# A change to a kernel

A Trainium2 kernel in raw Bass. Each change is traced through the code before it is run; then its result is given, and at the end why.

## The inputs

The reference program's inputs, by name, type and shape:

~~~text
x: float32 [32, 512, 512]
ctx_1024: float32 [32, 512, 512]
L0_xattn_Wq: float32 [512, 512]
L0_xattn_bq: float32 [512]
L0_xattn_Wk: float32 [512, 512]
L0_xattn_bk: float32 [512]
L0_xattn_Wv: float32 [512, 512]
L0_xattn_bv: float32 [512]
L0_ffn_W: float32 [512, 512]
L0_ffn_b: float32 [512]
L0_ffn_lora_down: float32 [4, 100]
L0_ffn_lora_up: float32 [50, 4]
L0_ffn_down_aux: float32 [100, 512]
L0_ffn_up_aux: float32 [512, 50]
~~~

## The kernel

This version passes the check below. Lines that stand in the diff are not repeated here, as marked.

~~~python
from contextlib import ExitStack
import concourse.bass as bass
from concourse import mybir
from concourse.alu_op_type import AluOpType as ALU
F32 = mybir.dt.float32
F32R = mybir.dt.float32r
ACT = mybir.ActivationFunctionType
AX_X = mybir.AxisListType.X
P = 128
EPS = 1e-5
def xattn_ffn_kernel(nc, x, ctxT, wq, wk, wvT, wT, bq, bk, bv, b_ffn,
                     lora_downT, lora_upT, down_aux, up_auxT, out):
    B, S, D = x.shape
    NT = D // P
    assert S == D == NT * P and B % 2 == 0 and B >= 4
    DDIM, RANK = lora_downT.shape
    UDIM = up_auxT.shape[0]
    DMA = 16
    with ExitStack() as stack:
        def sb(name, shape, dt=F32):
            return stack.enter_context(nc.sbuf_tensor(name, shape, dt))
        def pair(name, shape):
            return sb(name + "_hi", shape, F32R), sb(name + "_lo", shape, F32R)
        def bank(name):
            return stack.enter_context(nc.psum_tensor(name, [P, 512], F32))
        def sem(name):
            return stack.enter_context(nc.semaphore(name))
        m_hi, m_lo = pair("m", [P, NT, D])
        wv_hi, wv_lo = pair("wv", [P, NT, D])
        wf_hi, wf_lo = pair("wf", [P, NT, D])
        ctx_hi, ctx_lo = pair("ctx", [P, NT, S])
        xnT_hi, xnT_lo = pair("xnT", [P, NT, S])
        gT_hi, gT_lo = pair("gT", [P, NT, S])
        v_hi, v_lo = pair("v", [P, NT, D])
        rowT_hi, rowT_lo = pair("rowT", [P, NT, NT, P])
        x_sb = sb("x_sb", [P, 2, NT, D])
        ctx_raw = sb("ctx_raw", [P, NT, S])
        xn = sb("xn", [P, NT, D])
        row = sb("row", [P, NT, D])
        y_sb = sb("y_sb", [P, 2, D])
# ... lines 41 to 52 stand in the diff
        bq_col = sb("bq_col", [P, NT])
        bk_col = sb("bk_col", [P, NT])
        bv_rows = sb("bv_rows", [P, D])
        b_rows = sb("b_rows", [P, D])
        u_rows = sb("u_rows", [P, D])
        g_bias = sb("g_bias", [P, NT])
        bqbk = sb("bqbk", [P, 1])
        ident = sb("ident", [P, P])
        zeros = sb("zeros", [P, P])
        minus_half = sb("minus_half", [P, 1])
        stats = sb("stats", [P, NT, 6])
        mean_var = sb("mean_var", [P, NT, 2])
        var_eps = sb("var_eps", [P, NT])
        rstd = sb("rstd", [P, NT])
        stats1 = sb("stats1", [P, NT, 6])
        mean_var1 = sb("mean_var1", [P, NT, 2])
        var_eps1 = sb("var_eps1", [P, NT])
        rstd1 = sb("rstd1", [P, NT])
        q_dot_bk = sb("q_dot_bk", [P, 2, NT])
        top = sb("top", [P, NT])
        top_r = sb("top_r", [P, NT])
        shift = sb("shift", [P, NT])
        row_sum = sb("row_sum", [P, NT])
        inv_sum = sb("inv_sum", [P, NT])
        bank_gv = [bank("bank_gv0"), bank("bank_gv1")]
        bank_s = [bank("bank_s0"), bank("bank_s1")]
        bank_af = [bank("bank_af0"), bank("bank_af1")]
        bank_t = [bank("bank_t0"), bank("bank_t1")]
        wqk_in = sem("wqk_in")
# ... lines 82 to 87 stand in the diff
        half_set = sem("half_set")
        bk_spread = sem("bk_spread")
        m_done = sem("m_done")
        m_hi_set = sem("m_hi_set")
        m_lo_set = sem("m_lo_set")
        vec_done = sem("vec_done")
        vec_set = sem("vec_set")
        t_done = sem("t_done")
        t_set = sem("t_set")
        wf_done = sem("wf_done")
        wf_sum = sem("wf_sum")
        wf_hi_set = sem("wf_hi_set")
        wf_lo_set = sem("wf_lo_set")
        wv_hi_set = sem("wv_hi_set")
        wv_lo_set = sem("wv_lo_set")
        ctx_in = sem("ctx_in")
        x_in = [sem(f"x_in{j}") for j in range(NT)]
        y_out = [sem(f"y_out{k}") for k in range(2)]
        g_done = sem("g_done")
        s_done = sem("s_done")
        v_done = sem("v_done")
        a_done = sem("a_done")
        f_done = sem("f_done")
        xnT_done = sem("xnT_done")
        pT_done = sem("pT_done")
        xn1T_done = sem("xn1T_done")
        g_hi_set, g_lo_set = sem("g_hi_set"), sem("g_lo_set")
        v_hi_set, v_lo_set = sem("v_hi_set"), sem("v_lo_set")
        xnT_hi_set, xnT_lo_set = sem("xnT_hi_set"), sem("xnT_lo_set")
        pT_hi_set, pT_lo_set = sem("pT_hi_set"), sem("pT_lo_set")
        xn1T_hi_set, xn1T_lo_set = sem("xn1T_hi_set"), sem("xn1T_lo_set")
        ctx_hi_set, ctx_lo_set = sem("ctx_hi_set"), sem("ctx_lo_set")
        stats_set = sem("stats_set")
        mean_set = sem("mean_set")
        stats_seen = sem("stats_seen")
        eps_set = sem("eps_set")
        rstd_set = sem("rstd_set")
        xn_set = sem("xn_set")
        q_dot_set = sem("q_dot_set")
        xbv_set = sem("xbv_set")
        top_set = sem("top_set")
        top_r_set = sem("top_r_set")
        shift_set = sem("shift_set")
        p_set = sem("p_set")
        inv_set = sem("inv_set")
        x1_set = sem("x1_set")
        stats1_set = sem("stats1_set")
        mean1_set = sem("mean1_set")
        eps1_set = sem("eps1_set")
        rstd1_set = sem("rstd1_set")
        xn1_set = sem("xn1_set")
        x1b_set = sem("x1b_set")
        y_set = sem("y_set")
        def count(b, j):
            return b * NT + (j + 1)
        def tile(j):
            return slice(j * P, (j + 1) * P)
        def full(t):
            return t.bitcast(F32)
        def spread(bank_):
            return bank_[:, :].rearrange("p (c q) -> p c q", c=NT)
        def every_batch(engine, step):
            step(0, 0, first=True)
            with engine.Fori(0, B // 2 - 1) as t:
# ... lines 152 to 180 stand in the diff
                    sp.wait_ge(m_done, NT)
                    sp.wait_ge(vec_done, 1)
                for j in range(NT):
                    if not first:
                        sp.wait_ge(y_set, count(b - 1, j))
                        sp.dma_start(out[b - 1, tile(j), :], y_sb[:, j % 2, :]).then_inc(y_out[j % 2], DMA)
                    if not last:
                        sp.dma_start(x_sb[:, 1 - odd, j, :], x[b + 1, tile(j), :]).then_inc(x_in[j], DMA)
                if not last:
                    sp.wait_ge(ctx_lo_set, count(b, NT - 1))
                    sp.dma_start(ctx_raw[:, :, :], ctxT[b + 1].rearrange("(c p) s -> p c s", p=P)
                                 ).then_inc(ctx_in, DMA)
            every_batch(sp, step)
            for j in range(NT):
                sp.wait_ge(y_set, count(B - 1, j))
                sp.dma_start(out[B - 1, tile(j), :], y_sb[:, j % 2, :]).then_inc(y_out[j % 2], DMA)
            for k in range(2):
# ... lines 198 to 205 stand in the diff
            def hi_of_ctx(b, j):
# ... lines 207 to 223 stand in the diff
                    act.wait_ge(g_done, count(b, j))
                    act.activation(gT_hi[:, j, :], bank_gv[j % 2][:, :], ACT.Identity,
                                   bias=g_bias[:, j:j + 1]).then_inc(g_hi_set, 1)
                def hi_of_x1(j):
# ... lines 228 to 233 stand in the diff
                    hi_of_x1(0)
                    hi_of_x1(1)
                hi_of_g(2)
                if not first:
# ... lines 238 to 260 stand in the diff
                act.activation(rowT_hi[:, j, :, :], spread(bank_t[j % 2]), ACT.Identity).then_inc(xn1T_hi_set, 1)
        @block.gpsimd
        def _(pool):
            pool.memset(ident[:, :], 0.0).then_inc(ident_set, 1)
            pool.wait_ge(ident_set, 1)
            pool.affine_select(out=ident[:, :], in_=ident[:, :], compare_op=ALU.not_equal, fill=1.0, base=0,
                               pattern=[[-1, P]], channel_multiplier=1).then_inc(ident_set, 1)
            pool.memset(minus_half[:, :], -0.5).then_inc(half_set, 1)
            pool.wait_ge(half_set, 1)
            def rstd_of_x(b, j):
                pool.wait_ge(eps_set, count(b, j))
                pool.tensor_tensor(rstd[:, j:j + 1], var_eps[:, j:j + 1], minus_half[:, :], ALU.pow
                                   ).then_inc(rstd_set, 1)
            def add_bv(b, odd, j):
                pool.wait_ge(xn_set, count(b, j))
                pool.tensor_tensor(x_sb[:, odd, j, :], x_sb[:, odd, j, :], bv_rows[:, :], ALU.add
                                   ).then_inc(xbv_set, 1)
            def rows_of_x(b, odd):
                for j in range(NT):
                    rstd_of_x(b, j)
                    if j:
                        add_bv(b, odd, j - 1)
                add_bv(b, odd, NT - 1)
            pool.wait_ge(bias_in, 2 * DMA)
            rows_of_x(0, 0)
            def step(half, odd, first=False, last=False):
                b = half * 2 + odd
                def rstd_of_x1(j):
                    pool.wait_ge(eps1_set, count(b, j))
                    pool.tensor_tensor(rstd1[:, j:j + 1], var_eps1[:, j:j + 1], minus_half[:, :], ALU.pow
                                       ).then_inc(rstd1_set, 1)
                def add_b(j):
                    pool.wait_ge(xn1_set, count(b, j))
                    pool.tensor_tensor(x_sb[:, odd, j, :], x_sb[:, odd, j, :], b_rows[:, :], ALU.add
                                       ).then_inc(x1b_set, 1)
                for j in range(NT):
                    pool.wait_ge(ctx_hi_set, count(b, j))
                    pool.tensor_tensor(ctx_lo[:, j, :], ctx_raw[:, j, :], full(ctx_hi[:, j, :]), ALU.subtract
                                       ).then_inc(ctx_lo_set, 1)
                if not last:
                    rows_of_x(b + 1, 1 - odd)
                for j in range(NT):
                    rstd_of_x1(j)
                    if j:
                        add_b(j - 1)
                add_b(NT - 1)
            every_batch(pool, step)
        @block.vector
        def _(dve):
            dve.memset(zeros[:, :], 0.0).then_inc(zeros_set, 1)
# ... lines 311 to 320 stand in the diff
                dve.wait_ge(written, value)
                dve.sem_inc(stats_seen, 1)
            def stats_of_x(b, odd, j):
                dve.wait_ge(x_in[j], (b + 1) * DMA)
                dve.bn_stats(stats[:, j, :], x_sb[:, odd, j, :]).then_inc(stats_set, 1)
                aggregation_waits(stats_set, count(b, j))
                dve.bn_aggr(mean_var[:, j, :], stats[:, j, :]).then_inc(mean_set, 1)
                dve.wait_ge(mean_set, count(b, j))
                dve.tensor_scalar(var_eps[:, j:j + 1], mean_var[:, j, 1:2], EPS, None, ALU.add
                                  ).then_inc(eps_set, 1)
            def norm_of_x(b, odd, j):
                dve.wait_ge(rstd_set, count(b, j))
                dve.tensor_scalar(xn[:, j, :], x_sb[:, odd, j, :], mean_var[:, j, 0:1], rstd[:, j:j + 1],
                                  ALU.subtract, ALU.mult).then_inc(xn_set, 1)
            def q_dot_bk_of_x(b, odd, j):
                dve.wait_ge(xn_set, count(b, j))
                if j:
                    dve.wait_ge(q_dot_set, count(b, j - 1))
                elif not (isinstance(b, int) and b == 0):
                    dve.wait_ge(q_dot_set, count(b - 1, NT - 1))
                dve.tensor_tensor_reduce(dots[:, :], xn[:, j, :], u_rows[:, :], 1.0, bqbk[:, :], ALU.mult,
                                         ALU.add, q_dot_bk[:, odd, j:j + 1]).then_inc(q_dot_set, 1)
            def lo_of_x(b, j):
                dve.wait_ge(xnT_hi_set, count(b, j))
                lo_of(xnT_lo[:, :, tile(j)], spread(bank_t[1]), xnT_hi[:, :, tile(j)], xnT_lo_set)
            for j in range(NT):
                stats_of_x(0, 0, j)
# ... lines 348 to 379 stand in the diff
                    dve.wait_ge(g_hi_set, count(b, j))
                    dve.scalar_tensor_tensor(gT_lo[:, j, :], bank_gv[j % 2][:, :], g_bias[:, j:j + 1],
                                             full(gT_hi[:, j, :]), ALU.add, ALU.subtract
                                             ).then_inc(g_lo_set, 1)
# ... lines 384 to 404 stand in the diff
                    dve.wait_ge(q_dot_set, count(b, j))
                    dve.tensor_tensor(top_r[:, j:j + 1], top[:, j:j + 1], q_dot_bk[:, odd, j:j + 1], ALU.add
                                      ).then_inc(top_r_set, 1)
# ... lines 408 to 430 stand in the diff
                                             x_sb[:, odd, j, :], ALU.mult, ALU.add).then_inc(x1_set, 1)
                    dve.wait_ge(x1_set, count(b, j))
                    dve.bn_stats(stats1[:, j, :], x_sb[:, odd, j, :]).then_inc(stats1_set, 1)
                    aggregation_waits(stats1_set, count(b, j))
                    dve.bn_aggr(mean_var1[:, j, :], stats1[:, j, :]).then_inc(mean1_set, 1)
                    dve.wait_ge(mean1_set, count(b, j))
                    dve.tensor_scalar(var_eps1[:, j:j + 1], mean_var1[:, j, 1:2], EPS, None, ALU.add
                                      ).then_inc(eps1_set, 1)
# ... lines 439 to 445 stand in the diff
                dve.tensor_tensor(y_sb[:, j % 2, :], bank_af[j % 2][:, :], x_sb[:, odd, j, :], ALU.add
                                  ).then_inc(y_set, 1)
            every_batch(dve, step)
            for j in range(NT):
# ... lines 450 to 456 stand in the diff
                for c in range(NT):
                    (l_hi, l_lo), (r_hi, r_lo) = left(c), right(c)
                    pe.matmul(bank_[:, :], l_hi, r_hi, start=(c == 0), stop=False)
                    pe.matmul(bank_[:, :], l_hi, r_lo, start=False, stop=False)
                    last = pe.matmul(bank_[:, :], l_lo, r_hi, start=False, stop=(c == NT - 1))
                last.then_inc(done, 1)
            def transposes(bank_, source, done):
# ... lines 464 to 478 stand in the diff
                    pe.wait_ge(xnT_lo_set, count(b, j - 1))
                transposes(bank_t[1], xn[:, j, :], xnT_done)
            def transpose_x1(b, j):
                pe.wait_ge(xn1_set, count(b, j))
                transposes(bank_t[j % 2], row[:, j, :], xn1T_done)
            def ffn(b, j):
# ... lines 485 to 512 stand in the diff
                    if j >= 2:
# ... lines 514 to 519 stand in the diff
                            lambda c: (xnT_hi[:, c, :], xnT_lo[:, c, :]), g_done)
                def x1T(j):
                    if first:
                        return
                    if j == 0:
                        pe.wait_ge(pT_lo_set, count(b - 1, NT - 1))
                    elif j == 1:
                        pe.wait_ge(xnT_lo_set, count(b, NT - 1))
                    else:
                        pe.wait_ge(xn1T_lo_set, count(b - 1, j - 2))
                    transpose_x1(b - 1, j)
                g(0)
                g(1)
                x1T(0)
                x1T(1)
                g(2)
                x1T(2)
                x1T(3)
                g(3)
                if not first:
                    for j in range(NT):
                        if j < 2:
                            pe.wait_ge(x1_set, count(b - 1, j + 2))
# ... lines 543 to 561 stand in the diff
                        pe.wait_ge(pT_lo_set, count(b, j - 1))
                    elif not first:
# ... lines 564 to 577 stand in the diff
                    elif not first:
# ... lines 579 to 584 stand in the diff
                    pe.wait_ge(pT_lo_set, count(B - 1, NT - 1))
                elif j >= 2:
                    pe.wait_ge(xn1T_lo_set, count(B - 1, j - 2))
                transpose_x1(B - 1, j)
            for j in range(NT):
                pe.wait_ge(*((x1_set, count(B - 1, j + 2)) if j < 2 else (y_set, count(B - 1, j - 2))))
                ffn(B - 1, j)
_OUT = (32, 512, 512)
def kernel(x, ctx_1024, L0_xattn_Wq, L0_xattn_bq, L0_xattn_Wk, L0_xattn_bk, L0_xattn_Wv, L0_xattn_bv,
           L0_ffn_W, L0_ffn_b, L0_ffn_lora_down, L0_ffn_lora_up, L0_ffn_down_aux, L0_ffn_up_aux):
    import numpy as np
    import concourse.bacc as bacc
    from concourse.bass_utils import run_bass_kernel_spmd
    def column(v):
        return np.asarray(v).reshape(-1, P).T
    def rows(v):
        return np.broadcast_to(np.asarray(v), (P, v.shape[0]))
    def transposed(w):
        return np.swapaxes(np.asarray(w), -1, -2)
    layouts = {
        "x": x,
        "ctxT": transposed(ctx_1024),
        "wq": L0_xattn_Wq,
        "wk": L0_xattn_Wk,
        "wvT": transposed(L0_xattn_Wv),
        "wT": transposed(L0_ffn_W),
        "bq": column(L0_xattn_bq),
        "bk": column(L0_xattn_bk),
        "bv": rows(L0_xattn_bv),
        "b_ffn": rows(L0_ffn_b),
        "lora_downT": transposed(L0_ffn_lora_down),
        "lora_upT": transposed(L0_ffn_lora_up),
        "down_aux": L0_ffn_down_aux,
        "up_auxT": transposed(L0_ffn_up_aux),
    }
    nc = bacc.Bacc("TRN2", target_bir_lowering=False, num_devices=1)
    arrays, args = {}, []
    for name, value in layouts.items():
        a = np.ascontiguousarray(value)
        arrays[f"in_{name}"] = a
        args.append(nc.dram_tensor(f"in_{name}", a.shape, mybir.dt.from_np(a.dtype), kind="ExternalInput").ap())
    args.append(nc.dram_tensor("out_0", _OUT, F32, kind="ExternalOutput").ap())
    xattn_ffn_kernel(nc, *args)
    r = run_bass_kernel_spmd(nc, [arrays], core_ids=[0])
    return r.results[0]["out_0"]
~~~

## The check

Each version is built for the chip and then run in the instruction-level simulator with its race detector on. The run must end, and the outputs must be finite and agree with the reference within bounds. A version can fail by a data race, a semaphore race, a deadlock, NaN or inf, wrong values, a read of memory that it has not written, or a refusal by the build. The simulator fills memory that was never written with NaN and refuses most reads of bytes that still belong to an earlier tile.

## Change 1, to the kernel above

~~~diff
--- before.py
+++ after.py
@@ -41,12 +41,12 @@
         dots = sb("dots", [P, D])
         wk_raw = sb("wk_raw", [P, NT, D])
         wq_raw = x_sb[:, 1, :, :]
-        wvT_raw = ctx_raw
+        wvT_raw = sb("wvT_raw", [P, NT, D])
         wfT_raw = row
         down_sb = sb("down_sb", [DDIM, D])
         up_sb = sb("up_sb", [UDIM, D])
-        t1_sb = sb("t1_sb", [RANK, D])
-        t2_sb = sb("t2_sb", [UDIM, D])
+        t1_sb = y_sb[0:RANK, 0, :]
+        t2_sb = y_sb[0:UDIM, 1, :]
         ldT_sb = sb("ldT_sb", [DDIM, RANK])
         luT_sb = sb("luT_sb", [RANK, UDIM])
         bk_wide = sb("bk_wide", [P, NT, P])
@@ -82,6 +82,7 @@
         wv_in = sem("wv_in")
         zeros_set = sem("zeros_set")
         small_in = sem("small_in")
+        lora_in = sem("lora_in")
         wf_in = sem("wf_in")
         bias_in = sem("bias_in")
         ident_set = sem("ident_set")
@@ -152,29 +153,36 @@
                 step(t, 1)
                 step(t + 1, 0)
             step(B // 2 - 1, 1, last=True)
-        def v_phase(of_v, of_transposes):
-            of_v(0)
-            for j in range(1, NT):
+        def attention_order(of_v, of_scores, of_transposes, of_output):
+            for j in range(NT - 1):
                 of_v(j)
-                of_transposes(j - 1)
-            of_transposes(NT - 1)
+                of_scores(j)
+            of_v(NT - 1)
+            of_transposes(0)
+            of_scores(NT - 1)
+            of_transposes(1)
+            for j in range(NT):
+                of_output(j)
+                if j + 2 < NT:
+                    of_transposes(j + 2)
         block = stack.enter_context(nc.Block())
         @block.sync
         def _(sp):
             sp.dma_start(wq_raw, wq.rearrange("(c p) d -> p c d", p=P)).then_inc(wqk_in, DMA)
             sp.dma_start(wk_raw[:, :, :], wk.rearrange("(c p) d -> p c d", p=P)).then_inc(wqk_in, DMA)
+            for j in range(NT):
+                sp.dma_start(x_sb[:, 0, j, :], x[0, tile(j), :]).then_inc(x_in[j], DMA)
             sp.dma_start(bq_col[:, :], bq).then_inc(small_in, DMA)
             sp.dma_start(bk_col[:, :], bk).then_inc(small_in, DMA)
-            sp.dma_start(ldT_sb[:, :], lora_downT).then_inc(small_in, DMA)
-            sp.dma_start(luT_sb[:, :], lora_upT).then_inc(small_in, DMA)
-            sp.dma_start(down_sb[:, :], down_aux).then_inc(small_in, DMA)
-            sp.dma_start(up_sb[:, :], up_auxT).then_inc(small_in, DMA)
-            for j in range(NT):
-                sp.dma_start(x_sb[:, 0, j, :], x[0, tile(j), :]).then_inc(x_in[j], DMA)
+            sp.dma_start(ctx_raw[:, :, :], ctxT[0].rearrange("(c p) s -> p c s", p=P)).then_inc(ctx_in, DMA)
+            sp.dma_start(wvT_raw[:, :, :], wvT.rearrange("(c p) e -> p c e", p=P)).then_inc(wv_in, DMA)
             sp.dma_start(bv_rows[:, :], bv).then_inc(bias_in, DMA)
             sp.dma_start(b_rows[:, :], b_ffn).then_inc(bias_in, DMA)
-            sp.wait_ge(wv_lo_set, NT)
-            sp.dma_start(ctx_raw[:, :, :], ctxT[0].rearrange("(c p) s -> p c s", p=P)).then_inc(ctx_in, DMA)
+            sp.dma_start(ldT_sb[:, :], lora_downT).then_inc(lora_in, DMA)
+            sp.dma_start(luT_sb[:, :], lora_upT).then_inc(lora_in, DMA)
+            sp.dma_start(down_sb[:, :], down_aux).then_inc(lora_in, DMA)
+            sp.dma_start(up_sb[:, :], up_auxT).then_inc(lora_in, DMA)
+            sp.dma_start(wfT_raw[:, :, :], wT.rearrange("(c p) e -> p c e", p=P)).then_inc(wf_in, DMA)
             def step(half, odd, first=False, last=False):
                 b = half * 2 + odd
                 if first:
@@ -198,8 +206,6 @@
                 sp.wait_ge(y_out[k], DMA * (1 + B * NT // 2))
         @block.scalar
         def _(act):
-            act.dma_start(wvT_raw[:, :, :], wvT.rearrange("(c p) e -> p c e", p=P)).then_inc(wv_in, DMA)
-            act.dma_start(wfT_raw[:, :, :], wT.rearrange("(c p) e -> p c e", p=P)).then_inc(wf_in, DMA)
             def hi_of_x(b, j):
                 act.wait_ge(xnT_done, count(b, j))
                 act.activation(xnT_hi[:, :, tile(j)], spread(bank_t[1]), ACT.Identity).then_inc(xnT_hi_set, 1)
@@ -207,17 +213,14 @@
                 if j == 0:
                     act.wait_ge(ctx_in, (b + 1) * DMA)
                 act.activation(ctx_hi[:, j, :], ctx_raw[:, j, :], ACT.Identity).then_inc(ctx_hi_set, 1)
+            for c in range(NT):
+                act.wait_ge(m_done, c + 1)
+                act.activation(m_hi[:, c, :], bank_gv[c % 2][:, :], ACT.Identity).then_inc(m_hi_set, 1)
+                hi_of_x(0, c)
             act.wait_ge(wv_in, DMA)
             for c in range(NT):
                 act.activation(wv_hi[:, c, :], wvT_raw[:, c, :], ACT.Identity).then_inc(wv_hi_set, 1)
-            for c in range(NT):
-                act.wait_ge(m_done, c + 1)
-                act.activation(m_hi[:, c, :], bank_gv[c % 2][:, :], ACT.Identity).then_inc(m_hi_set, 1)
-            for j in range(NT):
-                hi_of_x(0, j)
-            for c in range(NT):
-                act.wait_ge(wf_sum, c + 1)
-                act.activation(wf_hi[:, c, :], wfT_raw[:, c, :], ACT.Identity).then_inc(wf_hi_set, 1)
+            act.wait_ge(vec_set, 2)
             def step(half, odd, first=False, last=False):
                 b = half * 2 + odd
                 def hi_of_g(j):
@@ -228,6 +231,22 @@
                     act.wait_ge(xn1T_done, count(b - 1, j))
                     act.activation(rowT_hi[:, j, :, :], spread(bank_t[j % 2]), ACT.Identity
                                    ).then_inc(xn1T_hi_set, 1)
+                def hi_of_v(j):
+                    act.wait_ge(v_done, count(b, j))
+                    act.activation(v_hi[:, j, :], bank_gv[j % 2][:, :], ACT.Identity).then_inc(v_hi_set, 1)
+                def probabilities(j):
+                    act.wait_ge(shift_set, count(b, j))
+                    act.activation(row[:, j, :], bank_s[j % 2][:, :], ACT.Exp, bias=shift[:, j:j + 1],
+                                   accum_out=row_sum[:, j:j + 1]).then_inc(p_set, 1)
+                def hi_of_p_and_x(j):
+                    act.wait_ge(pT_done, count(b, j))
+                    act.activation(rowT_hi[:, j, :, :], spread(bank_t[0]), ACT.Identity).then_inc(pT_hi_set, 1)
+                    if not last:
+                        hi_of_x(b + 1, j)
+                if not first:
+                    act.wait_ge(s_done, count(b - 1, NT - 1))
+                for j in range(NT):
+                    hi_of_ctx(b, j)
                 hi_of_g(0)
                 hi_of_g(1)
                 if not first:
@@ -238,23 +257,11 @@
                     hi_of_x1(2)
                     hi_of_x1(3)
                 hi_of_g(3)
-                if not first:
-                    act.wait_ge(v_done, count(b - 1, NT - 1))
-                for j in range(NT):
-                    hi_of_ctx(b, j)
-                for j in range(NT):
-                    act.wait_ge(shift_set, count(b, j))
-                    act.activation(row[:, j, :], bank_s[j % 2][:, :], ACT.Exp, bias=shift[:, j:j + 1],
-                                   accum_out=row_sum[:, j:j + 1]).then_inc(p_set, 1)
-                def hi_of_v(j):
-                    act.wait_ge(v_done, count(b, j))
-                    act.activation(v_hi[:, j, :], bank_gv[j % 2][:, :], ACT.Identity).then_inc(v_hi_set, 1)
-                def hi_of_p_and_x(j):
-                    act.wait_ge(pT_done, count(b, j))
-                    act.activation(rowT_hi[:, j, :, :], spread(bank_t[0]), ACT.Identity).then_inc(pT_hi_set, 1)
-                    if not last:
-                        hi_of_x(b + 1, j)
-                v_phase(hi_of_v, hi_of_p_and_x)
+                if first:
+                    for c in range(NT):
+                        act.wait_ge(wf_sum, c + 1)
+                        act.activation(wf_hi[:, c, :], wfT_raw[:, c, :], ACT.Identity).then_inc(wf_hi_set, 1)
+                attention_order(hi_of_v, probabilities, hi_of_p_and_x, lambda j: None)
             every_batch(act, step)
             for j in range(NT):
                 act.wait_ge(xn1T_done, count(B - 1, j))
@@ -311,10 +318,6 @@
             dve.wait_ge(zeros_set, 1)
             for k in range(2):
                 dve.sem_inc(y_out[k], DMA)
-            dve.wait_ge(small_in, 6 * DMA)
-            for c in range(NT):
-                dve.tensor_scalar(bk_wide[:, c, :], zeros[:, :], bk_col[:, c:c + 1], None, ALU.add
-                                  ).then_inc(bk_spread, 1)
             def lo_of(lo, whole, hi, done):
                 dve.tensor_tensor(lo, whole, full(hi), ALU.subtract).then_inc(done, 1)
             def aggregation_waits(written, value):
@@ -348,32 +351,36 @@
                 if j:
                     norm_of_x(0, 0, j - 1)
             norm_of_x(0, 0, NT - 1)
+            dve.wait_ge(small_in, 2 * DMA)
+            for c in range(NT):
+                dve.tensor_scalar(bk_wide[:, c, :], zeros[:, :], bk_col[:, c:c + 1], None, ALU.add
+                                  ).then_inc(bk_spread, 1)
+            for c in range(NT):
+                dve.wait_ge(m_hi_set, c + 1)
+                lo_of(m_lo[:, c, :], bank_gv[c % 2][:, :], m_hi[:, c, :], m_lo_set)
+                lo_of_x(0, c)
+            dve.wait_ge(vec_done, 1)
+            dve.tensor_copy(g_bias[:, :], bank_s[1][:, 0:NT]).then_inc(vec_set, 1)
+            dve.tensor_copy(bqbk[:, :], bank_s[1][:, NT:NT + 1]).then_inc(vec_set, 1)
+            dve.wait_ge(vec_done, 2)
+            dve.tensor_copy(u_rows[:, :], bank_s[0][:, :]).then_inc(vec_set, 1)
             for c in range(NT):
                 dve.wait_ge(wv_hi_set, c + 1)
                 lo_of(wv_lo[:, c, :], wvT_raw[:, c, :], wv_hi[:, c, :], wv_lo_set)
-            for c in range(NT):
-                dve.wait_ge(m_hi_set, c + 1)
-                lo_of(m_lo[:, c, :], bank_gv[c % 2][:, :], m_hi[:, c, :], m_lo_set)
-            for j in range(NT):
-                lo_of_x(0, j)
-            dve.wait_ge(vec_done, 1)
-            dve.tensor_copy(u_rows[:, :], bank_s[0][:, :]).then_inc(vec_set, 1)
-            dve.wait_ge(vec_done, 2)
-            dve.tensor_copy(g_bias[:, :], bank_s[1][:, 0:NT]).then_inc(vec_set, 1)
-            dve.tensor_copy(bqbk[:, :], bank_s[1][:, NT:NT + 1]).then_inc(vec_set, 1)
-            dve.wait_ge(t_done, 1)
-            dve.tensor_copy(t1_sb[:, :], bank_af[0][0:RANK, :]).then_inc(t_set, 1)
-            dve.wait_ge(t_done, 2)
-            dve.tensor_copy(t2_sb[:, :], bank_af[1][0:UDIM, :]).then_inc(t_set, 1)
-            dve.wait_ge(wf_in, DMA)
-            for c in range(NT):
-                dve.wait_ge(wf_done, c + 1)
-                dve.tensor_tensor(wfT_raw[:, c, :], bank_af[c % 2][:, :], wfT_raw[:, c, :], ALU.add
-                                  ).then_inc(wf_sum, 1)
-            for c in range(NT):
-                dve.wait_ge(wf_hi_set, c + 1)
-                lo_of(wf_lo[:, c, :], wfT_raw[:, c, :], wf_hi[:, c, :], wf_lo_set)
             dve.wait_ge(vec_set, 3)
+            def lora_and_wf():
+                dve.wait_ge(t_done, 1)
+                dve.tensor_copy(t1_sb[:, :], bank_af[0][0:RANK, :]).then_inc(t_set, 1)
+                dve.wait_ge(t_done, 2)
+                dve.tensor_copy(t2_sb[:, :], bank_af[1][0:UDIM, :]).then_inc(t_set, 1)
+                dve.wait_ge(wf_in, DMA)
+                for c in range(NT):
+                    dve.wait_ge(wf_done, c + 1)
+                    dve.tensor_tensor(wfT_raw[:, c, :], bank_af[c % 2][:, :], wfT_raw[:, c, :], ALU.add
+                                      ).then_inc(wf_sum, 1)
+                for c in range(NT):
+                    dve.wait_ge(wf_hi_set, c + 1)
+                    lo_of(wf_lo[:, c, :], wfT_raw[:, c, :], wf_hi[:, c, :], wf_lo_set)
             def step(half, odd, first=False, last=False):
                 b = half * 2 + odd
                 def lo_of_g(j):
@@ -384,21 +391,14 @@
                 def lo_of_x1(j):
                     dve.wait_ge(xn1T_hi_set, count(b - 1, j))
                     lo_of(rowT_lo[:, j, :, :], spread(bank_t[j % 2]), rowT_hi[:, j, :, :], xn1T_lo_set)
-                lo_of_g(0)
-                lo_of_g(1)
-                if not first:
-                    lo_of_x1(0)
-                    lo_of_x1(1)
-                lo_of_g(2)
-                if not first:
-                    lo_of_x1(2)
-                    lo_of_x1(3)
-                lo_of_g(3)
-                for j in range(NT):
-                    if not first:
-                        y_of(half - 1 + odd, 1 - odd, b - 1, j)
-                    q_dot_bk_of_x(b, odd, j)
-                for j in range(NT):
+                def lo_of_v(j):
+                    dve.wait_ge(v_hi_set, count(b, j))
+                    lo_of(v_lo[:, j, :], bank_gv[j % 2][:, :], v_hi[:, j, :], v_lo_set)
+                    if not last:
+                        if j:
+                            norm_of_x(b + 1, 1 - odd, j - 1)
+                        stats_of_x(b + 1, 1 - odd, j)
+                def maximum(j):
                     dve.wait_ge(s_done, count(b, j))
                     dve.tensor_reduce(top[:, j:j + 1], bank_s[j % 2][:, :], AX_X, ALU.max).then_inc(top_set, 1)
                     dve.wait_ge(top_set, count(b, j))
@@ -408,23 +408,17 @@
                     dve.wait_ge(top_r_set, count(b, j))
                     dve.tensor_tensor(shift[:, j:j + 1], q_dot_bk[:, odd, j:j + 1], top_r[:, j:j + 1],
                                       ALU.subtract).then_inc(shift_set, 1)
-                    if not last:
-                        stats_of_x(b + 1, 1 - odd, j)
-                def lo_of_v(j):
-                    if not last:
+                    if j == NT - 1 and not last:
                         norm_of_x(b + 1, 1 - odd, j)
-                    dve.wait_ge(v_hi_set, count(b, j))
-                    lo_of(v_lo[:, j, :], bank_gv[j % 2][:, :], v_hi[:, j, :], v_lo_set)
                 def lo_of_p_and_x(j):
                     dve.wait_ge(pT_hi_set, count(b, j))
                     lo_of(rowT_lo[:, j, :, :], spread(bank_t[0]), rowT_hi[:, j, :, :], pT_lo_set)
                     if not last:
                         lo_of_x(b + 1, j)
-                v_phase(lo_of_v, lo_of_p_and_x)
-                dve.wait_ge(p_set, count(b, NT - 1))
-                dve.reciprocal(inv_sum[:, :], row_sum[:, :]).then_inc(inv_set, 1)
-                dve.wait_ge(inv_set, b + 1)
-                for j in range(NT):
+                def x1_and_its_norm(j):
+                    dve.wait_ge(p_set, count(b, j))
+                    dve.reciprocal(inv_sum[:, j:j + 1], row_sum[:, j:j + 1]).then_inc(inv_set, 1)
+                    dve.wait_ge(inv_set, count(b, j))
                     dve.wait_ge(a_done, count(b, j))
                     dve.wait_ge(xbv_set, count(b, j))
                     dve.scalar_tensor_tensor(x_sb[:, odd, j, :], bank_af[j % 2][:, :], inv_sum[:, j:j + 1],
@@ -439,7 +433,24 @@
                     dve.wait_ge(rstd1_set, count(b, j))
                     dve.tensor_scalar(row[:, j, :], x_sb[:, odd, j, :], mean_var1[:, j, 0:1],
                                       rstd1[:, j:j + 1], ALU.subtract, ALU.mult).then_inc(xn1_set, 1)
-            def y_of(half, odd, b, j):
+                lo_of_g(0)
+                lo_of_g(1)
+                if not first:
+                    lo_of_x1(0)
+                    lo_of_x1(1)
+                lo_of_g(2)
+                if not first:
+                    lo_of_x1(2)
+                    lo_of_x1(3)
+                lo_of_g(3)
+                if first:
+                    lora_and_wf()
+                for j in range(NT):
+                    if not first:
+                        y_of(1 - odd, b - 1, j)
+                    q_dot_bk_of_x(b, odd, j)
+                attention_order(lo_of_v, maximum, lo_of_p_and_x, x1_and_its_norm)
+            def y_of(odd, b, j):
                 dve.wait_ge(f_done, count(b, j))
                 dve.wait_ge(x1b_set, count(b, j))
                 dve.wait_ge(y_out[j % 2], (b * 2 + (1 + j // 2)) * DMA)
@@ -450,7 +461,7 @@
                 dve.wait_ge(xn1T_hi_set, count(B - 1, j))
                 lo_of(rowT_lo[:, j, :, :], spread(bank_t[j % 2]), rowT_hi[:, j, :, :], xn1T_lo_set)
             for j in range(NT):
-                y_of(B // 2 - 1, 1, B - 1, j)
+                y_of(1, B - 1, j)
         @block.tensor
         def _(pe):
             def product(bank_, left, right, done):
@@ -464,15 +475,6 @@
                 for c in range(NT):
                     last = pe.transpose(bank_[:, tile(c)], source[:, tile(c)], ident[:, :])
                 last.then_inc(done, 1)
-            pe.wait_ge(wqk_in, 2 * DMA)
-            for c in range(NT):
-                if c >= 2:
-                    pe.wait_ge(m_lo_set, c - 1)
-                for e in range(NT):
-                    last = pe.matmul(bank_gv[c % 2][:, :], wq_raw[:, e, tile(c)], wk_raw[:, e, :],
-                                     start=(e == 0), stop=(e == NT - 1))
-                last.then_inc(m_done, 1)
-            pe.wait_ge(ident_set, 2)
             def transpose_x(b, j):
                 pe.wait_ge(xn_set, count(b, j))
                 if j:
@@ -485,28 +487,36 @@
                 pe.wait_ge(xn1T_lo_set, count(b, j))
                 product(bank_af[j % 2], lambda c: (rowT_hi[:, j, c, :], rowT_lo[:, j, c, :]),
                         lambda c: (wf_hi[:, c, :], wf_lo[:, c, :]), f_done)
-            for j in range(NT):
-                transpose_x(0, j)
+            pe.wait_ge(ident_set, 2)
+            pe.wait_ge(wqk_in, 2 * DMA)
+            for c in range(NT):
+                if c >= 2:
+                    pe.wait_ge(m_lo_set, c - 1)
+                for e in range(NT):
+                    last = pe.matmul(bank_gv[c % 2][:, :], wq_raw[:, e, tile(c)], wk_raw[:, e, :],
+                                     start=(e == 0), stop=(e == NT - 1))
+                last.then_inc(m_done, 1)
+                transpose_x(0, c)
             pe.wait_ge(bk_spread, NT)
-            for e in range(NT):
-                last = pe.matmul(bank_s[0][:, :], bk_wide[:, e, :], wq_raw[:, e, :], start=(e == 0), stop=(e == NT - 1))
-            last.then_inc(vec_done, 1)
             for c in range(NT + 1):
                 for e in range(NT):
                     left = wk_raw[:, e, tile(c)] if c < NT else bk_wide[:, e, :]
                     last = pe.matmul(bank_s[1][:, c:c + 1], left, bq_col[:, e:e + 1], start=(e == 0), stop=(e == NT - 1))
             last.then_inc(vec_done, 1)
-            pe.matmul(bank_af[0][0:RANK, :], ldT_sb[:, :], down_sb[:, :], start=True, stop=True).then_inc(t_done, 1)
-            pe.wait_ge(t_set, 1)
-            pe.matmul(bank_af[1][0:UDIM, :], luT_sb[:, :], t1_sb[:, :], start=True, stop=True).then_inc(t_done, 1)
-            pe.wait_ge(t_set, 2)
-            for c in range(NT):
-                if c >= 2:
-                    pe.wait_ge(wf_sum, c - 1)
-                pe.matmul(bank_af[c % 2][:, :], t2_sb[:, tile(c)], up_sb[:, :], start=True, stop=True
-                          ).then_inc(wf_done, 1)
-            pe.wait_ge(m_lo_set, NT)
-            pe.wait_ge(vec_set, 3)
+            for e in range(NT):
+                last = pe.matmul(bank_s[0][:, :], bk_wide[:, e, :], wq_raw[:, e, :], start=(e == 0), stop=(e == NT - 1))
+            last.then_inc(vec_done, 1)
+            def lora_and_wf():
+                pe.wait_ge(lora_in, 4 * DMA)
+                pe.matmul(bank_af[0][0:RANK, :], ldT_sb[:, :], down_sb[:, :], start=True, stop=True).then_inc(t_done, 1)
+                pe.wait_ge(t_set, 1)
+                pe.matmul(bank_af[1][0:UDIM, :], luT_sb[:, :], t1_sb[:, :], start=True, stop=True).then_inc(t_done, 1)
+                pe.wait_ge(t_set, 2)
+                for c in range(NT):
+                    if c >= 2:
+                        pe.wait_ge(wf_sum, c - 1)
+                    pe.matmul(bank_af[c % 2][:, :], t2_sb[:, tile(c)], up_sb[:, :], start=True, stop=True
+                              ).then_inc(wf_done, 1)
             def step(half, odd, first=False, last=False):
                 b = half * 2 + odd
                 def g(j):
@@ -514,6 +524,8 @@
                         pe.wait_ge(g_lo_set, count(b, j - 2))
                     elif not first:
                         pe.wait_ge(v_lo_set, count(b - 1, j + 2))
+                    elif j == 0:
+                        pe.wait_ge(m_lo_set, NT)
                     if j == 0:
                         pe.wait_ge(xnT_lo_set, count(b, NT - 1))
                     product(bank_gv[j % 2], lambda c: (m_hi[:, c, tile(j)], m_lo[:, c, tile(j)]),
@@ -543,19 +555,28 @@
                         else:
                             pe.wait_ge(y_set, count(b - 1, j - 2))
                         ffn(b - 1, j)
-                pe.wait_ge(g_lo_set, count(b, NT - 1))
-                pe.wait_ge(ctx_lo_set, count(b, NT - 1))
-                for j in range(NT):
-                    if j >= 2 or not first:
-                        pe.wait_ge(p_set, b * NT + (j - 1))
+                def v(j):
+                    if j == 0:
+                        pe.wait_ge(ctx_lo_set, count(b, NT - 1))
+                        if first:
+                            pe.wait_ge(wv_lo_set, NT)
+                    if j < 2:
+                        pe.wait_ge(g_lo_set, count(b, j + 2))
+                    else:
+                        pe.wait_ge(v_lo_set, count(b, j - 2))
+                    product(bank_gv[j % 2], lambda c: (ctx_hi[:, c, tile(j)], ctx_lo[:, c, tile(j)]),
+                            lambda c: (wv_hi[:, c, :], wv_lo[:, c, :]), v_done)
+                def scores(j):
+                    if j == 0:
+                        pe.wait_ge(g_lo_set, count(b, NT - 1))
+                        if first:
+                            pe.wait_ge(vec_set, 3)
+                    if j >= 2:
+                        pe.wait_ge(p_set, count(b, j - 2))
+                    elif not first:
+                        pe.wait_ge(p_set, count(b - 1, j + 2))
                     product(bank_s[j % 2], lambda c: (gT_hi[:, c, tile(j)], gT_lo[:, c, tile(j)]),
                             lambda c: (ctx_hi[:, c, :], ctx_lo[:, c, :]), s_done)
-                if first:
-                    pe.wait_ge(wv_lo_set, NT)
-                def v(j):
-                    pe.wait_ge(*((v_lo_set, count(b, j - 2)) if j >= 2 else (g_lo_set, count(b, j + 2))))
-                    product(bank_gv[j % 2], lambda c: (ctx_hi[:, c, tile(j)], ctx_lo[:, c, tile(j)]),
-                            lambda c: (wv_hi[:, c, :], wv_lo[:, c, :]), v_done)
                 def pT_and_xT(j):
                     pe.wait_ge(p_set, count(b, j))
                     if j:
@@ -564,14 +585,16 @@
                         pe.wait_ge(xn1T_lo_set, count(b - 1, 2))
                     transposes(bank_t[0], row[:, j, :], pT_done)
                     if not last:
-                        if j == 0:
-                            pe.wait_ge(*((xnT_lo_set, count(b, 3)) if first else (xn1T_lo_set, count(b - 1, 3))))
+                        if j == 0 and first:
+                            pe.wait_ge(xnT_lo_set, NT)
+                        elif j == 0:
+                            pe.wait_ge(xn1T_lo_set, count(b - 1, 3))
                         transpose_x(b + 1, j)
-                v_phase(v, pT_and_xT)
-                if first:
-                    pe.wait_ge(wf_lo_set, NT)
-                pe.wait_ge(v_lo_set, count(b, NT - 1))
-                for j in range(NT):
+                def output(j):
+                    if j == 0:
+                        pe.wait_ge(v_lo_set, count(b, NT - 1))
+                        if first:
+                            pe.wait_ge(wf_lo_set, NT)
                     pe.wait_ge(pT_lo_set, count(b, j))
                     if j >= 2:
                         pe.wait_ge(x1_set, count(b, j - 2))
@@ -579,6 +602,9 @@
                         pe.wait_ge(y_set, count(b - 1, j + 2))
                     product(bank_af[j % 2], lambda c: (rowT_hi[:, j, c, :], rowT_lo[:, j, c, :]),
                             lambda c: (v_hi[:, c, :], v_lo[:, c, :]), a_done)
+                if first:
+                    lora_and_wf()
+                attention_order(v, scores, pT_and_xT, output)
             every_batch(pe, step)
             for j in range(NT):
                 if j == 0:
~~~

### Trace

1. Hunks in order.
 - SBUF: `wvT_raw` gets its own [P, NT, D]; `t1_sb`, `t2_sb` become views of `y_sb` slots 0 and 1.
 - New semaphore `lora_in`.
 - `v_phase` becomes `attention_order`, used by ACT, DVE and PE.
 - SP: loads reordered; the wvT and wfT loads move here from ACT; the ctx load loses its `wv_lo_set` wait.
 - ACT: preamble interleaves `m_hi` with `hi_of_x`; ctx moves to the head of the step; wf work moves into the first step.
 - DVE: bk_wide after the norms; `vec_done` consumers swapped; `lora_and_wf` in the first step; inv_sum per tile; `y_of` loses `half`.
 - PE: transposes interleaved with M; the two `vec_done` groups swapped; lora moved; v/scores/transposes/output reordered.

2. Space, since growth is 8192 - 4096 bytes. Eight pairs take 131072; `x_sb` 16384; `ctx_raw`, `xn`, `row` 24576; `y_sb` 4096; `dots` 2048; `wk_raw` and `wvT_raw` 16384; down/up 4096; `bk_wide` 2048; three row tensors 6144; ident and zeros 1024. That is 207872. Columns and statistics add about 490, ldT and luT at most 1024: about 209400, perhaps 210000 with padding. The Trainium skill's SBUF page gives 224 less 16 KiB, 212992. It fits.

3. `t1_sb[:, :]` is [RANK, 512] at partition 0, `t2_sb[:, tile(c)]` is [UDIM, 128]. Both are fp32 in SBUF, legal for DVE output and PE input. Does `y_of` overwrite them too early? The first `y_of` stands in step 1 and waits `f_done`; DVE has already waited `wf_done` 1 to 4, which follow the last t2 read. No SP store reads `y_sb` before `y_set`. Closed by those waits.

4. Preamble loop on PE, c = 0: M into `bank_gv[0]`, `m_done` 1, then `transpose_x(0, 0)` waits `xn_set` 1. DVE has all four norms before `bk_wide`, and the pool supplies rstd after `bias_in` 32. ACT does m_hi 0, x 0; DVE m_lo 0, x_lo 0. c = 1: the transpose waits `xnT_lo_set` 1, met. c = 2 waits `m_lo_set` 1. c = 3 is alike. No cycle, and `bank_t[1]` is freed each time.

5. The swapped `vec_done` groups. PE now issues first the loop over NT + 1 columns, which writes `bank_s[1]` from `wk_raw`, `bk_wide` and `bq_col`, and its last matmul does `then_inc(vec_done, 1)`: value 1. Then come four matmuls `pe.matmul(bank_s[0][:, :], bk_wide[:, e, :], wq_raw[:, e, :], ...)`, whose last gives value 2. DVE follows: value 1 precedes the `g_bias` and `bqbk` copies, value 2 the `u_rows` copy. Those readers agree. Who else waits on `vec_done`?

6. SP does. In its first step the unchanged lines are `sp.wait_ge(m_done, NT)` and `sp.wait_ge(vec_done, 1)`. What does that wait protect? `wq_raw = x_sb[:, 1, :, :]`, and with b = 0, odd = 0, SP next issues `sp.dma_start(x_sb[:, 1 - odd, j, :], x[b + 1, tile(j), :])`, writing `x_sb[:, 1, j, :]` for j = 0 to 3. That is the storage of `wq_raw`. Before the change value 1 came from the `wq_raw` group, so the wait covered the last reader. Now value 1 comes from the group that reads `wk_raw`, and the `wq_raw` reads come after it.

7. Does anything else order them? SP's initial loads carry no waits; the removed `wv_lo_set` wait was the only one in that queue ahead of the step. `m_done` NT precedes both vec groups. The step prints no further wait before the x loads: `y_set` is under `if not first`, and `ctx_lo_set` comes after them. So the DMA for j = 0 may start once `bank_s[1]` is complete, while PE reads `wq_raw[:, 0, :]` through `wq_raw[:, 3, :]`. On PE's side no instruction waits on the x[1] load before these matmuls. Write and read of `x_sb[:, 1]` are unordered in both directions. If the new bytes arrived first, `u_rows` would also be wrong, but the missing edge exists on every schedule.

8. Remaining places. `row` as `wfT_raw`: ACT writes `row` in `probabilities` after `shift_set`, which DVE raises after its `wf_lo` reads in its own queue; the Trainium skill calls the VectorE queue strict FIFO, and a chain of semaphore waits (`q_dot_set`, `top_set`, `top_r_set`) lies between. `bank_af` for `output(0)` is covered by `wf_lo_set` NT.

9. First step for deadlock: ACT does ctx 0 to 3, g 0 to 3, then waits `wf_sum`; PE does g, then lora, with DVE at `t_done` after `lo_of_g(3)`. The ctx load does not wait on a later instruction. `wf_sum` 1 and 2 release PE's c = 2 and 3. No cycle.

10. Attention order on PE: v0 s0 v1 s1 v2 s2 v3 T0 s3 T1 o0 T2 o1 T3 o2 o3. v2 waits `v_lo_set` 1, s2 waits `p_set` 1, T1 waits `pT_lo_set` 1; ACT and DVE produce these in the same sequence. Norms of batch b + 1: norm 0 in `lo_of_v(1)`, norm 3 in `maximum(3)`, with T3 of x after it. The pool's rstd 0, rstd 1, add 0 sequence matches. For a middle batch, `ctx_hi` is rewritten after `s_done(b - 1, 3)`, and s3 stands behind v3. `inv_set` counts per tile, 4b + j + 1, as waited.

11. Weighing: space, deadlock and the aliases close. The `vec_done` swap leaves SP waiting for the wrong group, and the x[1] load into `x_sb[:, 1]` is unordered with PE's reads of `wq_raw`. It is met in the first batch on any schedule. The forecast is a data race in SBUF, reported before any value comparison.

Verdict before the run: it fails with a data race (chance of passing: 4 in 100).

### Result

The version failed with a data race.

~~~text
RaceCondition: Single-core race (core 0)
WRITE(x_sb) without proper synchronization with prior op READ(x_sb) which is PE instruction #53, but this WRITE is only synchronized with PE instructions through #52. The current op is SDMA packets on HWDGE queue of SP (qSPDynamicHW) engines 0,1,2,3,4,5,6,7,8,9,10,11,12,13,14,15 (#17 on engine 0).
Prior Instruction I-1785 :  PE Matmult out=[dt.float32@bank_s0_set:[[512, 128], [1, 512]]] in=[dt.float32@x_sb_set+2048:[[4096, 128], [1, 512]], dt.float32@bk_wide_set:[[512, 128], [1, 128]]] start_tensor_calc=True stop_tensor_calc=False tile_size=(128, 128) tile_position=(0, 0) 
Current Instruction I-71 :  SP DMACopy wait:S[vec_done]>=1 out=[dt.float32@x_sb_set+2048:[[4096, 128], [1, 512]]] in=[dt.float32@in_x_set+262144:[[512, 128], [1, 512]]] queue=qSPDynamicHW mode=Copy oob_is_err=True cce_op=AluOpType.bypass single_packet=False ant_dge_precooked=True  update:S[x_in0]+=16
~~~

## Trying a fix

Steps 6 and 7 found it. PE instruction #53 is the first matmul into `bank_s[0]`, reading `wq_raw[:, 0, :]` at `x_sb` offset 2048; `vec_done` 1 reaches only #52, yet releases the `x[1]` load there. SP needs the second increment.

~~~diff
--- before.py
+++ after.py
@@ -188,5 +188,5 @@
                 if first:
                     sp.wait_ge(m_done, NT)
-                    sp.wait_ge(vec_done, 1)
+                    sp.wait_ge(vec_done, 2)
                 for j in range(NT):
                     if not first:
~~~

Value 2 comes from the last matmul that reads `wq_raw`, so all four loads into `x_sb[:, 1]` then follow every such read. PE reaches it through `bk_spread` and the preamble transposes, none of which needs SP's first step, so no cycle arises. DVE's waits already match the new order, and no space is added. The remaining risk is a fault behind this one, in the reordered attention or a left-out line; the printed bank and row reuses close when recounted. Chance of passing: 90 in 100.

The patched version passed the check.

The pass confirms that value 2 orders the x[1] loads after the `wq_raw` reads, and that no second fault was hidden as far as the simulator checks; the patched version was not run on a chip. The patch cures the fault and keeps the swap. No other printed wait on `vec_done` needs mending.

## Why change 1 failed

A semaphore wait covers only what is ordered before the increment that it counts. In this code the increment sits on the last matmul of a group, and the Trainium skill's TensorE page says matmuls complete in program order. Before the change, that order and the first group's increment protected the aliased bytes. On a chip nothing else orders the two either: if x[1] bytes landed early, `u_rows` would be wrong; how often that would happen was not run.

The trace in hindsight. Steps 5 to 7 decided it and hold: step 5 found the swap, step 6 the SP wait that kept its old value, and step 7 the absence of another edge. The pass of the patched version agrees with the closings on space, aliases and deadlock in steps 2, 3, 4, 8, 9 and 10 as far as the simulator checks them. The trace named no second fault, and the run showed none.

To carry over. When a change swaps two producer groups that increment one semaphore, recheck every engine that waits on it, including unchanged DMA waits, for which buffer reads each value now covers, above all where a load reuses an aliased buffer.
